# RWKV block with adaptive layer norm and top-two mixture of experts

A Trainium2 kernel in raw Bass, and a series of changes to it. Each change is traced through the code, then its result is given.

A first stage goes over NQ = 4 quarters of the 2048 token columns: layer norms, transposes, and the projections into `K`, `V` and `SR`. Then NG = 8 groups of 256 columns move through TURNS = 11 turns, so that in one turn the vector engine runs the recurrence of one group while the group before it gets its attention output and channel mix and two older groups pass through the gate and the experts. Expert buffers such as `HT`, `SL` and `H3V` have two halves chosen by `e % 2`, and the second part of each hidden product is made by Pool or, in the last turns, by the vector engine. `Steps` objects turn each named instruction into a semaphore count, and every engine waits for the count of the step it depends on. A range check on `K`, `w_v` and `u_v` selects `general_path`, a step-by-step recurrence, when the fast form is out of range.

## The inputs

The reference program's inputs, by name, type and shape:

~~~text
L0_attn_x: float32 [8, 256, 128]
L0_attn_time_decay: float32 [128]
L0_attn_time_first: float32 [128]
L0_attn_time_shift: float32 [1, 1, 128]
L0_attn_Wk: float32 [128, 128]
L0_attn_Wv: float32 [128, 128]
L0_attn_Wr: float32 [128, 128]
L0_attn_Wck: float32 [128, 512]
L0_attn_Wcv: float32 [512, 128]
L0_attn_Wcr: float32 [128, 128]
L0_attn_ln1_g: float32 [128]
L0_attn_ln1_b: float32 [128]
L0_attn_ln2_g: float32 [128]
L0_attn_ln2_b: float32 [128]
L0_ffn_w_gate: float32 [128, 8]
L0_ffn_w1: float32 [8, 128, 256]
L0_ffn_w3: float32 [8, 128, 256]
L0_ffn_w2: float32 [8, 256, 128]
L0_c: float32 [8, 128]
L0_wmod: float32 [128, 768]
~~~

## The kernel

This version passes the check below. Parts that the changes do not touch are left out, as marked.

~~~python
from contextlib import ExitStack
from itertools import chain
import concourse.bass as bass
from concourse import mybir
F32 = mybir.dt.float32
I32 = mybir.dt.int32
U32 = mybir.dt.uint32
ALU = mybir.AluOpType
ACT = mybir.ActivationFunctionType
AX_X = mybir.AxisListType.X
RMAX = bass.bass_isa.ReduceOp.max
P = 128
LN_EPS = 1e-5
MIN_GATE = 0.25
PP_START = -1e38
R_CAP = 2.0 ** 60
NOTHING = 1e-30
K_SAFE = 12.0
W_SAFE = 16.0
class Steps:
    def __init__(self, sem, names):
        self.sem, self.per = sem, len(names)
        self.at = {n: i + 1 for i, n in enumerate(names)}
        self.now = 0
    def value(self, group, name):
        return group * self.per + self.at[name]
    def step(self, name):
        assert self.at[name] == self.now % self.per + 1, name
        self.now += 1
        return 1
def first(g):
    return isinstance(g, int) and g == 0
def adaln_rwkv_moe(nc, x, time_decay, time_first, time_shift, Wk, Wv, Wr, Wck, Wcv, Wcr,
                   ln1_g, ln1_b, ln2_g, ln2_b, w_gate, w1, w3, w2, c, wmod, out):
    B, T, C = x.shape
    E, _, HID = w1.shape
    assert C == P and P % B == 0
    TS = P // B
    NT = T // TS
    GT = 2
    NG = NT // GT
    GS = GT * TS
    GN = GT * P
    N = B * T
    QT = 4
    NQ = NT // QT
    QN = QT * P
    FM = Wck.shape[1] // P
    HM = HID // P
    SLOTS = 2 * E
    LATE = 3
    FIRST_FULL = 4
    TURNS = NG + 3
    RP = 4
    with ExitStack() as ctx:
        def sb(name, shape, dt=F32):
            return ctx.enter_context(nc.sbuf_tensor(name, shape, dt))
        def pb(name):
            return ctx.enter_context(nc.psum_tensor(name, [P, 512], F32))
        def sem(name):
            return ctx.enter_context(nc.semaphore(name))
        def steps(name, names):
            return Steps(sem(name), names)
        X = sb("X", [P, NT, C])
        H = sb("H", [P, NT, C])
        HSh = sb("HSh", [P, B + N])
        K = sb("K", [P, N])
        V = sb("V", [P, N])
        SR = sb("SR", [P, N])
        Q = sb("Q", [P, N + B])
        YS = sb("YS", [P, N])
# ... lines 72 to 75 left out
        WK = sb("WK", [P, C])
        WV = sb("WV", [P, C])
        WR = sb("WR", [P, C])
        WCK = sb("WCK", [P, FM * P])
        WCV = sb("WCV", [P, FM, C])
        WCR = sb("WCR", [P, C])
        WG = sb("WG", [P, E])
        WMOD = sb("WMOD", [P, 6 * C])
        CB = sb("CB", [B, C])
        CSW = sb("CSW", [B, 1])
        CS = sb("CS", [B, C])
        CT = sb("CT", [P, P])
        MOD = sb("MOD", [P, 6, C])
        GSG = sb("GSG", [P, 2, C])
        GAB = sb("GAB", [P, 2, C])
        VEC = sb("VEC", [P, 8])
        w_v, u_v, g1_v, b1_v, g2_v, b2_v, sh_v = (VEC[:, i:i + 1] for i in range(7))
        UE = sb("UE", [P, 2])
        ident = sb("ident", [P, P])
        zero = sb("zero", [P, P])
        NHALF = sb("NHALF", [P, QT])
        IOTA = sb("IOTA", [P, E])
        STAT = sb("STAT", [P, 2, QT, 6])
        MV = sb("MV", [P, 2, QT, 2])
        VE = sb("VE", [P, 2, QT])
        RS = sb("RS", [P, 2, QT])
        XN = sb("XN", [P, QT, C])
        HN = sb("HN", [P, QT, C])
        KM = sb("KM", [P, NQ + 2])
        VA = sb("VA", [P, 2])
        KMM = sb("KMM", [P, 1])
        KMA = sb("KMA", [P, 1])
        FLAG = sb("FLAG", [P, 1], I32)
        REC = sb("REC", [P, 2, GS + 1, 6, B])
        RQ, RG, RR_, RBB, RU, RINV = range(6)
# ... lines 111 to 115 left out
        EB = sb("EB", [P, GS, B])
        EAA = sb("EAA", [P, GS, B])
        E2V = sb("E2V", [P, GS, B])
        DEN = sb("DEN", [P, GS, B])
        NUM = sb("NUM", [P, GS, B])
        RDEN = sb("RDEN", [P, GS, B])
        YY = sb("YY", [P, GN])
        AA = sb("AA", [P, GS + 1, B])
        ATT = sb("ATT", [P, GN])
# ... lines 125 to 127 left out
        RRT = sb("RRT", [P, GN])
        KR = sb("KR", [P, FM * GN])
        KQ = sb("KQ", [P, FM, GN])
        T1 = sb("T1", [P, GT, C])
        XA = sb("XA", [P, GT, C])
        XG = sb("XG", [P, GT, C])
# ... lines 134 to 136 left out
        LG = sb("LG", [P, GT, E])
        MX = sb("MX", [P, GT, 8])
        IX = sb("IX", [P, GT, 8], U32)
        IXF = sb("IXF", [P, GT, 2])
        DF = sb("DF", [P, GT])
        TH = sb("TH", [P, GT])
        PR = sb("PR", [P, GT, 2])
        WA = sb("WA", [P, 2, GT, E])
        WT = sb("WT", [P, GT, E])
        WE = sb("WE", [P, GT, E])
        SL = sb("SL", [P, 2, HM * GN])
        H3V = sb("H3V", [P, 2, GN])
        HT = sb("HT", [P, 2, HM, GN])
        YW = sb("YW", [P, 2, GT, C])
        ACC = sb("ACC", [P, GT, C])
        OG = sb("OG", [P, GT, C])
        OUT = sb("OUT", [P, GT, C])
# ... lines 154 to 219 left out
        def row(v):
            return v.rearrange("(p o) -> p o", o=1)
        def difference_cols(q):
            return max(GN + B, q * QN - B), (q + 1) * QN - B
        def last_part(g):
            return min(NQ - 1, -(-((g + 1) * GN + 2 * B) // QN) - 1) if isinstance(g, int) else NQ - 1
        def cols(g, n=GN):
            return bass.ds(g * n, n)
        def ranks(g):
            return bass.ds(g * GT, GT)
        def groups(t):
            def group(g):
                return g if not isinstance(g, int) or 0 <= g < NG else None
            return group(t), group(t - 1), group(t - 2), group(t - 3)
        def expert(t, j):
            _, _, gate, late = groups(t)
            return (late, E - LATE + j) if j < LATE else (gate, j - LATE)
        def ahead(t, j):
            _, _, gate, _ = groups(t)
            return expert(t, j + 1) if j + 1 < E else (gate, E - LATE)
        def second_half(g, e):
            last = (g - NG + 3) * E + e - (E - LATE) if isinstance(g, int) else -1
            return (m_last, last + 1) if last >= 0 else (m_second.sem, m_second.value(g, e))
        def tile3(ap):
            return ap.rearrange("p (t b) -> p t b", b=B)
# ... lines 245 to 264 left out
        def _(pool):
# ... lines 266 to 274 left out
            def deviations(q):
                pool.wait_ge(ln_dve.sem, ln_dve.value(q, "eps"))
                pool.tensor_tensor(RS[:, 0, :], VE[:, 0, :], NHALF[:], ALU.pow) \
                    .then_inc(ln_pool.sem, ln_pool.step("rs"))
            def deviations2(q):
                pool.wait_ge(ln2_dve.sem, ln2_dve.value(q, "eps"))
                pool.tensor_tensor(RS[:, 1, :], VE[:, 1, :], NHALF[:], ALU.pow) \
                    .then_inc(ln2_pool.sem, ln2_pool.step("rs"))
            def differences(q):
                c0, c1 = difference_cols(q)
                pool.wait_ge(ln_act.sem, ln_act.value(q, "k"))
                pool.tensor_tensor(YS[:, c0:c1], K[:, c0:c1], K[:, c0 + B:c1 + B], ALU.subtract) \
                    .then_inc(dk_pool.sem, dk_pool.step("dk"))
                pool.wait_ge(dk_pool.sem, dk_pool.value(q, "dk"))
                pool.tensor_scalar(YS[:, c0:c1], YS[:, c0:c1], -2.0 * K_SAFE, 2.0 * K_SAFE, ALU.max, ALU.min) \
                    .then_inc(dk_pool.sem, dk_pool.step("clip"))
# ... lines 291 to 300 left out
            def y_part(g):
                if not first(g):
                    pool.wait_ge(y_dve.sem, y_dve.value(g - 1, "y"))
                pool.wait_ge(ln_act.sem, ln_act.value(0 if first(g) else NQ - 1, "v"))
                pool.wait_ge(y_dve.sem, y_dve.value(g, "e2"))
                pool.tensor_tensor(F2V[:], F2[:], tile3(V[:, cols(g)]), ALU.mult).then_inc(y_pool.sem, y_pool.step("f2v"))
                pool.tensor_tensor(E2V[:], E2[:], tile3(V[:, cols(g)]), ALU.mult).then_inc(y_pool.sem, y_pool.step("e2v"))
                pool.wait_ge(y_dve.sem, y_dve.value(g, "eb"))
                pool.tensor_tensor(DEN[:], EB[:], E2[:], ALU.add).then_inc(y_pool.sem, y_pool.step("den"))
            def y_numerator(g):
                pool.wait_ge(y_dve.sem, y_dve.value(g, ("aa", B - 1)))
                pool.tensor_tensor(EAA[:], E1[:], AA[:, 0:GS, :], ALU.mult).then_inc(y_pool.sem, y_pool.step("ea"))
                pool.wait_ge(y_pool.sem, y_pool.value(g, "ea"))
                pool.tensor_tensor(NUM[:], EAA[:], E2V[:], ALU.add).then_inc(y_pool.sem, y_pool.step("num"))
            def hidden_half(g, e):
                if e >= 2:
                    pool.wait_ge(p_pe.sem, p_pe.value(g, e - 2))
                elif not first(g):
                    pool.wait_ge(p_pe.sem, p_pe.value(g - 1, E - 2 + e))
                pool.wait_ge(s_act.sem, s_act.value(g, ("silu", e)))
                pool.tensor_tensor(HT[:, e % 2, 1, :], SL[:, e % 2, GN:], H3V[:, e % 2, :], ALU.mult) \
                    .then_inc(m_second.sem, m_second.step(e))
            def a_ln2(g):
                pool.wait_ge(a_dve.sem, a_dve.value(g, "eps"))
                pool.tensor_tensor(RS[:, 0, 0:GT], VE[:, 0, 0:GT], NHALF[:, 0:GT], ALU.pow).then_inc(a_pool.sem, a_pool.step("rs"))
            def a_residual(g):
                pool.wait_ge(g_dve.sem, g_dve.value(g, "xa"))
                pool.tensor_tensor(XG[:], XA[:], gate_rows(0), ALU.mult).then_inc(g_pool.sem, g_pool.step("xg"))
                pool.wait_ge(g_pool.sem, g_pool.value(g, "xg"))
                pool.tensor_tensor(X[:, ranks(g), :], XG[:], X[:, ranks(g), :], ALU.add).then_inc(g_pool.sem, g_pool.step("xr"))
            def a_ln3(g):
                pool.wait_ge(g_dve.sem, g_dve.value(g, "eps3"))
                pool.tensor_tensor(RS[:, 1, 0:GT], VE[:, 1, 0:GT], NHALF[:, 0:GT], ALU.pow).then_inc(g_pool.sem, g_pool.step("rs3"))
# ... lines 334 to 342 left out
            def finish(g):
                pool.wait_ge(e_pool.sem, e_pool.value(g, f"a{E - 1}"))
                pool.tensor_tensor(OG[:], ACC[:], gate_rows(1), ALU.mult).then_inc(e_pool.sem, e_pool.step("og"))
                pool.wait_ge(e_pool.sem, e_pool.value(g, "og"))
                if not first(g):
                    pool.wait_ge(stored, g * (16 * GT))
                pool.tensor_tensor(OUT[:], OG[:], X[:, ranks(g), :], ALU.add).then_inc(e_pool.sem, e_pool.step("out"))
            def gate_rows(k):
                return GAB[:, k:k + 1, :].broadcast_to((P, GT, C))
# ... lines 352 to 378 left out
        def _(act):
# ... lines 380 to 396 left out
            act.activation(HSh[:, 0:B], zero[:, 0:B], ACT.Identity, bias=sh_v).then_inc(shift_set, 1)
            act.activation(UE[:, 0:1], u_v, ACT.Exp).then_inc(u_act.sem, u_act.step("u"))
            act.activation(UE[:, 1:2], u_v, ACT.Exp, scale=-1.0).then_inc(u_act.sem, u_act.step("iu"))
            def first_stage(q):
                act.wait_ge(ln_pe.sem, ln_pe.value(q, "t"))
                act.activation(HSh[:, bass.ds(q * QN + B, QN)], pA[:], ACT.Identity, bias=b1_v,
                                           scale=g1_v).then_inc(ln_act.sem, ln_act.step("hs"))
                act.wait_ge(ln_pe.sem, ln_pe.value(q, "k"))
                act.copy(K[:, cols(q, QN)], pH1[0][:]).then_inc(ln_act.sem, ln_act.step("k"))
                if q == 0:
                    act.wait_ge(dk_dve.sem, dk_dve.value(0, "clip"))
                    act.activation(Q[:, 0:GN + B], YS[:, 0:GN + B], ACT.Exp, bias=w_v).then_inc(q_act.sem, q_act.step("first"))
                act.activation(H3T[:, cols(q, QN)], pH1[0][:], ACT.Abs).then_inc(ln_act.sem, ln_act.step("abs_k"))
                act.wait_ge(ln_pe.sem, ln_pe.value(q, "v"))
                act.copy(V[:, cols(q, QN)], pH3[0][:]).then_inc(ln_act.sem, ln_act.step("v"))
                act.wait_ge(ln_pe.sem, ln_pe.value(q, "r"))
                act.activation(SR[:, cols(q, QN)], pH1[1][:], ACT.Tanh, scale=0.5).then_inc(ln_act.sem, ln_act.step("r"))
            def exponentials(q):
                c0, c1 = difference_cols(q)
                act.wait_ge(dk_pool.sem, dk_pool.value(q, "clip"))
                act.activation(Q[:, c0:c1], YS[:, c0:c1], ACT.Exp, bias=w_v).then_inc(q_act.sem, q_act.step(("q", q)))
            for q in range(NQ):
                first_stage(q)
# ... lines 420 to 440 left out
            def a_mix(g, i):
                if i == 0:
# ... lines 443 to 445 left out
                    act.activation(RRT[:], pA[:, 0:GN], ACT.Tanh, scale=0.5).then_inc(a_act.sem, a_act.step("rr"))
                half = slice(i * FM * GN // 2, (i + 1) * FM * GN // 2)
                act.wait_ge(a_pe.sem, a_pe.value(g, f"kk{i}"))
                act.activation(KR[:, half], (pB, pC)[i][:], ACT.Relu).then_inc(a_act.sem, a_act.step(f"re{i}"))
                act.wait_ge(a_act.sem, a_act.value(g, f"re{i}"))
                kq = KQ[:, i * FM // 2:(i + 1) * FM // 2, :].rearrange("p m n -> p (m n)")
                act.activation(kq, KR[:, half], ACT.Square).then_inc(a_act.sem, a_act.step(f"sq{i}"))
            def a_h3(g):
                act.wait_ge(g_pe.sem, g_pe.value(g, "t_h3"))
                act.copy(H3S[:], pB[:, 0:GN]).then_inc(g_act.sem, g_act.step("h3s"))
                act.copy(H3T[:, cols(g)], pB[:, 0:GN]).then_inc(g_act.sem, g_act.step("h3t"))
            def a_gate(g):
                act.wait_ge(g_dve.sem, g_dve.value(g, "df"))
                act.activation(TH[:], DF[:], ACT.Tanh, scale=0.5).then_inc(g_act.sem, g_act.step("th"))
            def silu(g, e):
                if e >= 2:
                    act.wait_ge(m_first.sem, m_first.value(g, e - 2))
                    act.wait_ge(*second_half(g, e - 2))
                elif not first(g):
                    act.wait_ge(m_first.sem, m_first.value(g - 1, E - 2 + e))
                    act.wait_ge(*second_half(g - 1, E - 2 + e))
                act.wait_ge(h_pe.sem, h_pe.value(g, e))
                act.copy(H3V[:, e % 2, :], pH3[e % 2][:, GN:]).then_inc(s_act.sem, s_act.step(("h3", e)))
                act.activation(SL[:, e % 2], pH1[e % 2][:], ACT.Silu).then_inc(s_act.sem, s_act.step(("silu", e)))
            def weigh(g, e):
                if e >= 2:
                    act.wait_ge(e_pool.sem, e_pool.value(g, f"a{max(e - 2, 1)}"))
                elif not first(g):
                    act.wait_ge(e_pool.sem, e_pool.value(g - 1, f"a{E - 2 + e}"))
                act.wait_ge(p_pe.sem, p_pe.value(g, e))
                if e == 0:
                    act.wait_ge(we_dve.sem, we_dve.value(g, "we"))
                for n in range(GT):
                    act.activation(YW[:, e % 2, n], pY[:, n * C:(n + 1) * C], ACT.Copy, scale=WE[:, n, e:e + 1]) \
                        .then_inc(w_act.sem, w_act.step((e, n)))
            def turn(t):
                _, att, gate, late = groups(t)
                for slot in range(SLOTS):
                    if slot == 3 and gate is not None:
                        a_h3(gate)
                    if slot == 6 and gate is not None:
                        a_gate(gate)
                    if slot == 7 and att is not None:
                        a_hs2(att)
                    g, e = expert(t, slot // 2) if slot % 2 else ahead(t, slot // 2)
# ... lines 491 to 504 left out
        def _(dve):
            def wait_apart(semaphore, value):
                dve.wait_ge(semaphore, value)
                if not isinstance(value, int):
                    dve.sem_inc(passed, 1)
            def modulation():
                dve.wait_ge(mod_pe.sem, mod_pe.value(0, "first"))
                dve.tensor_scalar(MOD[:, 1, :], pH3[1][:, C:2 * C], 1.0, None, ALU.add) \
                    .then_inc(mod_dve.sem, mod_dve.step("sa"))
                dve.tensor_copy(MOD[:, 0, :], pH3[1][:, 0:C]).then_inc(mod_dve.sem, mod_dve.step("ca"))
                dve.wait_ge(mod_dve.sem, mod_dve.value(0, "ca"))
# ... lines 516 to 542 left out
            def stats(q):
                yield from part_stats(q, 0, lambda n: X[:, q * QT + n, :], ln_dve)
# ... lines 545 to 557 left out
            def normed(q):
                dve.wait_ge(ln2_pool.sem, ln2_pool.value(q, "rs"))
                if not first(q):
                    dve.wait_ge(ln_pe.sem, ln_pe.value(q - 1, "t"))
                for n in range(QT):
                    dve.tensor_scalar(HN[:, n, :], H[:, q * QT + n, :], MV[:, 1, n, 0:1], RS[:, 1, n:n + 1],
                                      ALU.subtract, ALU.mult).then_inc(ln2_dve.sem, ln2_dve.step(("n", n)))
                    yield
            def first_difference():
                dve.wait_ge(ln_act.sem, ln_act.value(0, "k"))
                dve.tensor_tensor(YS[:, 0:GN + B], K[:, 0:GN + B], K[:, B:GN + 2 * B], ALU.subtract) \
                    .then_inc(dk_dve.sem, dk_dve.step("dk"))
                dve.wait_ge(dk_dve.sem, dk_dve.value(0, "dk"))
                dve.tensor_scalar(YS[:, 0:GN + B], YS[:, 0:GN + B], -2.0 * K_SAFE, 2.0 * K_SAFE, ALU.max, ALU.min) \
                    .then_inc(dk_dve.sem, dk_dve.step("clip"))
            def largest_k(q):
                dve.wait_ge(ln_act.sem, ln_act.value(q, "abs_k"))
                dve.tensor_reduce(KM[:, q:q + 1], H3T[:, q * QN:(q + 1) * QN], AX_X, ALU.max) \
                    .then_inc(kmax_dve.sem, kmax_dve.step(("km", q)))
                yield
            def range_check():
                dve.scalar_tensor_tensor(VA[:], VEC[:, 0:2], -1.0, VEC[:, 0:2], ALU.mult, ALU.max) \
                    .then_inc(kmax_dve.sem, kmax_dve.step("wu"))
                yield
                dve.wait_ge(kmax_dve.sem, kmax_dve.value(0, "wu"))
                dve.tensor_scalar(KM[:, NQ:NQ + 2], VA[:], K_SAFE / W_SAFE, None, ALU.mult) \
                    .then_inc(kmax_dve.sem, kmax_dve.step("um"))
                yield
                dve.wait_ge(kmax_dve.sem, kmax_dve.value(0, "um"))
                dve.tensor_reduce(KMM[:], KM[:], AX_X, ALU.max).then_inc(kmax_dve.sem, kmax_dve.step("max"))
                yield
            def choose_path():
                dve.wait_ge(kmax_all, 1)
                dve.tensor_scalar(FLAG[:], KMA[:], K_SAFE, None, ALU.is_gt).then_inc(kmax_dve.sem, kmax_dve.step("flag"))
                dve.wait_ge(kmax_dve.sem, kmax_dve.value(0, "flag"))
                outside = dve.value_load(FLAG[0:1, 0:1])
                dve.wait_ge(ln_act.sem, ln_act.value(NQ - 1, "v"))
                dve.wait_ge(q_act.sem, q_act.value(0, ("q", NQ - 1)))
                with dve.If(outside > 0):
                    general_path()
            def rest_of_first_stage():
                dve.wait_ge(x_rest, 16 * (NT - QT))
                yield from stats(1)
                for q in range(1, NQ):
                    yield from modulated(q)
                    if q + 1 < NQ:
                        yield from stats(q + 1)
                    yield from largest_k(q - 1)
                    yield from normed(q)
            dve.memset(REC[:, 0, 0, :, :], 0.0).then_inc(wkv_start.sem, wkv_start.step("z"))
            dve.memset(AA[:, 0, :], 0.0).then_inc(wkv_start.sem, wkv_start.step("aa"))
            dve.wait_ge(wkv_start.sem, wkv_start.value(0, "z"))
            dve.memset(REC[:, 0, 0, RG, :], 1.0).then_inc(wkv_start.sem, wkv_start.step("g"))
            dve.memset(REC[:, 0, 0, RBB, :], 1.0).then_inc(wkv_start.sem, wkv_start.step("bb"))
            dve.memset(REC[:, 0, 0, RINV, :], 1e30).then_inc(wkv_start.sem, wkv_start.step("inv"))
            def wkv_steps(g, half, s0, s1, side):
                for s in range(s0, s1):
                    if s > 0 or first(g):
                        was, now = REC[:, half, s], REC[:, half, s + 1]
                    else:
                        was, now = REC[:, 1 - half, GS], REC[:, half, 1]
                    if s > 0:
                        dve.wait_ge(wkv.sem, wkv.value(g, ("g", s - 1)))
                    elif first(g):
                        dve.wait_ge(wkv_start.sem, wkv_start.value(0, "q"))
                    else:
                        dve.wait_ge(wkv.sem, wkv.value(g - 1, ("g", GS - 1)))
                    u2 = was[:, RU:RU + 1, :].broadcast_to((P, 2, B))
                    dve.scalar_tensor_tensor(now[:, RR_:RBB + 1, :], u2, 1.0, was[:, RQ:RG + 1, :],
                                             ALU.add, ALU.mult).then_inc(wkv.sem, wkv.step(("rb", s)))
                    if s == 0:
                        dve.wait_ge(q_act.sem, q_act.value(0, "first" if first(g) else ("q", last_part(g))))
                        dve.tensor_copy(REC[:, half, 1:, RQ, :], tile3(Q[:, bass.ds(g * GN + B, GN)])) \
                            .then_inc(wkv.sem, wkv.step("q"))
# ... lines 632 to 634 left out
                    dve.scalar_tensor_tensor(now[:, RU, :], now[:, RR_, :], R_CAP, now[:, RBB, :],
                                             ALU.min, ALU.mult).then_inc(wkv.sem, wkv.step(("u", s)))
                    dve.reciprocal(now[:, RINV, :], now[:, RR_, :]).then_inc(wkv.sem, wkv.step(("inv", s)))
                    if s == 0:
                        last = REC[:, 0 if first(g) else 1 - half, 0 if first(g) else GS, RG:]
                        dve.tensor_copy(REC[:, half, 0, RG:], last).then_inc(wkv.sem, wkv.step("carry"))
                    else:
                        next(side, None)
# ... lines 643 to 645 left out
                    next(side, None)
            def y_records(g, half):
                before, r_inv = REC[:, half, 0:GS, RR_, :], REC[:, half, 0:GS, RINV, :]
                if first(g):
                    dve.wait_ge(u_act.sem, u_act.value(0, "iu"))
                else:
                    dve.wait_ge(y_pool.sem, y_pool.value(g - 1, "num"))
                dve.wait_ge(wkv.sem, wkv.value(g, ("g", GS - 1)))
                dve.tensor_scalar(F1[:], before, 1.0, None, ALU.min).then_inc(y_dve.sem, y_dve.step("f1"))
                yield
                dve.tensor_scalar(F2[:], r_inv, 1.0, None, ALU.min).then_inc(y_dve.sem, y_dve.step("f2"))
                yield
                dve.tensor_scalar(E1[:], before, UE[:, 1:2], 1.0, ALU.mult, ALU.min).then_inc(y_dve.sem, y_dve.step("e1"))
                yield
                dve.tensor_scalar(E2[:], r_inv, UE[:, 0:1], 1.0, ALU.mult, ALU.min).then_inc(y_dve.sem, y_dve.step("e2"))
                yield
                dve.wait_ge(y_dve.sem, y_dve.value(g, "e1"))
                dve.tensor_tensor(EB[:], E1[:], REC[:, half, 0:GS, RBB, :], ALU.mult).then_inc(y_dve.sem, y_dve.step("eb"))
                yield
            def y_scan(g):
# ... lines 666 to 674 left out
            def y_reciprocal(g):
                dve.wait_ge(y_pool.sem, y_pool.value(g, "den"))
                piece = GS // RP
                for i in range(RP):
                    dve.reciprocal(RDEN[:, i * piece:(i + 1) * piece, :], DEN[:, i * piece:(i + 1) * piece, :]) \
                        .then_inc(y_dve.sem, y_dve.step(("rden", i)))
                    yield
            def y_att(g):
                if not first(g):
                    dve.wait_ge(y_dve.sem, y_dve.value(g - 1, "att"))
                dve.wait_ge(y_dve.sem, y_dve.value(g, ("rden", RP - 1)))
                dve.wait_ge(y_pool.sem, y_pool.value(g, "num"))
                dve.tensor_tensor(tile3(YY[:]), NUM[:], RDEN[:], ALU.mult).then_inc(y_dve.sem, y_dve.step("y"))
                yield
                dve.tensor_copy(AA[:, 0, :], AA[:, GS, :]).then_inc(y_dve.sem, y_dve.step("carry"))
                yield
                dve.wait_ge(y_dve.sem, y_dve.value(g, "y"))
                if first(g):
                    dve.wait_ge(ln_act.sem, ln_act.value(0, "r"))
                else:
                    dve.wait_ge(a_pe.sem, a_pe.value(g - 1, "t_att"))
# ... lines 696 to 709 left out
            def xr(g):
                return lambda n: X[:, bass.ds(g * GT + n, 1), :].rearrange("p o c -> p (o c)")
# ... lines 712 to 720 left out
            def a_x2(g):
                dve.wait_ge(a_pool.sem, a_pool.value(g, "rs"))
                for n in range(GT):
                    dve.tensor_scalar(X2N[:, n, :], X1[:, n, :], MV[:, 0, n, 0:1], RS[:, 0, n:n + 1],
                                                 ALU.subtract, ALU.mult).then_inc(a_dve.sem, a_dve.step(("n", n)))
                    yield
# ... lines 727 to 738 left out
            def a_stats3(g):
                wait_apart(g_pool.sem, g_pool.value(g, "xr"))
                yield from norm(g, xr(g), 1, g_dve, "st3", "ag3", "eps3")
            def a_n3(g):
                dve.wait_ge(g_dve.sem, g_dve.value(g, "eps3"))
                for n in range(GT):
                    dve.scalar_tensor_tensor(N3[:, n, :], xr(g)(n), MV[:, 1, n, 0:1], MOD[:, 4, :],
                                             ALU.subtract, ALU.mult).then_inc(g_dve.sem, g_dve.step(("n3", n)))
                    yield
# ... lines 748 to 788 left out
            def weights_in(g):
                if not first(g):
                    dve.wait_ge(w_act.sem, w_act.value(g - 1, (E - 1, GT - 1)))
                dve.wait_ge(g_dve.sem, g_dve.value(g, "wt"))
                dve.tensor_copy(WE[:], WT[:]).then_inc(we_dve.sem, we_dve.step("we"))
                yield
            def hidden_half(g, e, both):
                if e >= 2:
                    dve.wait_ge(p_pe.sem, p_pe.value(g, e - 2))
                elif not first(g):
                    dve.wait_ge(p_pe.sem, p_pe.value(g - 1, E - 2 + e))
                dve.wait_ge(s_act.sem, s_act.value(g, ("silu", e)))
                dve.tensor_tensor(HT[:, e % 2, 0, :], SL[:, e % 2, 0:GN], pH3[e % 2][:, 0:GN], ALU.mult) \
                    .then_inc(m_first.sem, m_first.step(e))
                yield
                if both:
                    dve.tensor_tensor(HT[:, e % 2, 1, :], SL[:, e % 2, GN:], H3V[:, e % 2, :], ALU.mult) \
                        .then_inc(m_last, 1)
                    yield
            def side_work(t, half, slot):
                _, att, gate, _ = groups(t)
                if att is not None:
                    if first(att) and slot == 1:
                        yield from largest_k(NQ - 1)
                        yield from range_check()
                    if first(att) and slot == 3:
                        choose_path()
                    if slot == (3 if first(att) else 0):
                        yield from y_records(att, 1 - half)
                    if slot == (4 if first(att) else 2):
                        yield from y_scan(att)
                    if slot == (5 if first(att) else 3):
                        yield from y_reciprocal(att)
                    if slot == (7 if first(att) else 4):
                        yield from y_att(att)
                    if slot == (9 if first(att) else 5):
                        yield from a_x1(att)
                    if slot == (11 if first(att) else 7):
                        yield from a_x2(att)
                    if slot == (15 if first(att) else 12):
                        yield from a_mixed(att)
                    if slot == (15 if first(att) else 14):
                        yield from a_stats3(att)
                        yield from a_n3(att)
                if gate is not None:
                    if slot == 1:
                        yield from a_h3(gate)
                    if slot == 5:
                        yield from a_top2(gate)
                    if slot == 7:
                        yield from a_weights(gate)
                        yield from weights_in(gate)
            def turn(t, half):
                rec, _, _, _ = groups(t)
                side = iter(())
# ... lines 844 to 854 left out
            def general_path():
                count = [0]
                per = 17
                dve.memset(sPP[:], PP_START)
                dve.memset(sAA[:], 0.0)
                dve.memset(sBB[:], 1.0).then_inc(slow_copy, 1)
                dve.wait_ge(slow_copy, 1)
                dve.sem_clear(slow_copy)
                with dve.Fori(0, T) as t:
                    kt, vt = K[:, cols(t, B)], V[:, cols(t, B)]
                    def link(ins):
                        count[0] += 1
                        ins.then_inc(slow_dve, 1)
                        if count[0] == per:
                            wait_apart(slow_dve, t * per + count[0])
                        else:
                            dve.wait_ge(slow_dve, t * per + count[0])
                    link(dve.tensor_tensor(sM[:], sPP[:], kt, ALU.max))
                    link(dve.scalar_tensor_tensor(sP[:], kt, u_v, sPP[:], ALU.add, ALU.max))
                    link(dve.tensor_tensor(sD[:, 0], sPP[:], sP[:], ALU.subtract))
                    link(dve.scalar_tensor_tensor(sD[:, 1], kt, u_v, sP[:], ALU.add, ALU.subtract))
                    link(dve.tensor_tensor(sD[:, 2], sPP[:], sM[:], ALU.subtract))
                    link(dve.tensor_tensor(sD[:, 3], kt, sM[:], ALU.subtract))
                    link(dve.tensor_scalar(sT[:, 8], sM[:], w_v, None, ALU.add))
                    dve.wait_ge(slow_act, t * 2 + 1)
                    link(dve.tensor_tensor(sT[:, 0:2], sE[:, 0:4:2], sAA[:].rearrange("p (o b) -> p o b", o=1)
                                           .broadcast_to((P, 2, B)), ALU.mult))
                    link(dve.tensor_tensor(sT[:, 2:4], sE[:, 1:4:2], vt.rearrange("p (o b) -> p o b", o=1)
                                           .broadcast_to((P, 2, B)), ALU.mult))
                    link(dve.tensor_tensor(sT[:, 4:6], sE[:, 0:4:2], sBB[:].rearrange("p (o b) -> p o b", o=1)
                                           .broadcast_to((P, 2, B)), ALU.mult))
                    link(dve.tensor_tensor(sT[:, 0], sT[:, 0], sT[:, 2], ALU.add))
                    link(dve.tensor_tensor(sAA[:], sT[:, 1], sT[:, 3], ALU.add))
                    link(dve.tensor_tensor(sT[:, 6], sT[:, 4], sE[:, 1], ALU.add))
                    link(dve.reciprocal(sT[:, 7], sT[:, 6]))
                    link(dve.tensor_tensor(vt, sT[:, 0], sT[:, 7], ALU.mult))
                    link(dve.tensor_tensor(sBB[:], sT[:, 5], sE[:, 3], ALU.add))
                    dve.wait_ge(slow_act, t * 2 + 2)
                    link(dve.tensor_tensor(sPP[:], sT[:, 8], sL[:], ALU.add))
                    assert count[0] == per
                dve.memset(REC[:], NOTHING).then_inc(slow_copy, 1)
                dve.memset(Q[:], NOTHING).then_inc(slow_copy, 1)
                dve.memset(UE[:], 1.0).then_inc(slow_copy, 1)
                dve.wait_ge(slow_copy, 3)
                for field, value in ((RG, 1.0), (RBB, 1.0), (RINV, 1.0 / NOTHING)):
                    for half in range(2):
                        dve.memset(REC[:, half, :, field, :], value).then_inc(slow_copy, 1)
                dve.wait_ge(slow_copy, 9)
            dve.wait_ge(pool_const.sem, pool_const.value(0, "rest"))
            dve.wait_ge(x_first, 16 * QT)
            for _ in stats(0):
                pass
            modulation()
            for _ in chain(modulated(0), normed(0)):
                pass
            rest_of_modulation()
            first_difference()
            dve.wait_ge(q_act.sem, q_act.value(0, "first"))
            dve.wait_ge(wkv_start.sem, wkv_start.value(0, "inv"))
            dve.tensor_copy(REC[:, 0, 0, RQ, :], Q[:, 0:B]).then_inc(wkv_start.sem, wkv_start.step("q"))
            side = rest_of_first_stage()
            wkv_steps(0, 0, 0, GS, side)
            for _ in side:
                pass
# ... lines 919 to 926 left out
        def _(pe):
# ... lines 928 to 938 left out
            def first_stage(q):
                if not first(q):
                    pe.wait_ge(ln_act.sem, ln_act.value(q - 1, "r"))
                for n in range(QT):
                    pe.wait_ge(ln2_dve.sem, ln2_dve.value(q, ("n", n)))
                    ins = pe.transpose(pA[:, n * P:(n + 1) * P], HN[:, n, :], ident[:])
                ins.then_inc(ln_pe.sem, ln_pe.step("t"))
                pe.wait_ge(ln_act.sem, ln_act.value(q, "hs"))
                for w, p, name in ((WK, pH1[0], "k"), (WV, pH3[0], "v"), (WR, pH1[1], "r")):
                    pe.matmul(p[:], w[:], HSh[:, cols(q, QN)], start=True, stop=True).then_inc(ln_pe.sem, ln_pe.step(name))
            first_stage(0)
            with pe.Fori(1, NQ) as q:
# ... lines 951 to 954 left out
            pe.wait_ge(mod_dve.sem, mod_dve.value(0, "rest"))
            pe.wait_ge(ln_act.sem, ln_act.value(NQ - 1, "r"))
            def to_tokens(src, dst):
                for n in range(GT):
                    ins = pe.transpose(dst[:, n * P:(n + 1) * P], src(n), ident[:])
                return ins
            def a_att(g):
                if not first(g):
                    pe.wait_ge(g_dve.sem, g_dve.value(g - 1, "t1"))
                pe.wait_ge(y_dve.sem, y_dve.value(g, "att"))
                to_tokens(lambda n: ATT[:, n * P:(n + 1) * P], pA).then_inc(a_pe.sem, a_pe.step("t_att"))
            def a_x2(g):
                pe.wait_ge(a_dve.sem, a_dve.value(g, ("n", GT - 1)))
                to_tokens(lambda n: X2N[:, n, :], pA).then_inc(a_pe.sem, a_pe.step("t_x2"))
            def a_mix(g):
                pe.wait_ge(a_act.sem, a_act.value(g, "hs2"))
                for n in range(GT):
                    ins = pe.matmul(pA[:, n * C:(n + 1) * C], HS2[:, n * P:(n + 1) * P], WCR[:], start=True, stop=True)
                ins.then_inc(a_pe.sem, a_pe.step("rr"))
                if not first(g):
                    pe.wait_ge(g_dve.sem, g_dve.value(g - 1, "lg"))
                a_half(0)
            def a_half(i):
                for m in range(FM // 2):
                    f = i * FM // 2 + m
                    ins = pe.matmul((pB, pC)[i][:, m * GN:(m + 1) * GN], WCK[:, f * P:(f + 1) * P], HS2[:, 0:GN],
                                    start=True, stop=True)
                ins.then_inc(a_pe.sem, a_pe.step(f"kk{i}"))
            def a_kv(g):
                pe.wait_ge(a_act.sem, a_act.value(g, "rr"))
                for n in range(GT):
                    for f in range(FM):
                        if n == 0 and f in (0, FM // 2):
                            pe.wait_ge(a_act.sem, a_act.value(g, "sq0" if f == 0 else "sq1"))
                        ins = pe.matmul(pA[:, n * C:(n + 1) * C], KQ[:, f, n * P:(n + 1) * P], WCV[:, f, :],
                                        start=(f == 0), stop=(f == FM - 1))
                ins.then_inc(a_pe.sem, a_pe.step("kv"))
            def a_h3(g):
                pe.wait_ge(g_dve.sem, g_dve.value(g, ("h3", GT - 1)))
                to_tokens(lambda n: H3[:, n, :], pB).then_inc(g_pe.sem, g_pe.step("t_h3"))
            def a_logits(g):
                pe.wait_ge(g_act.sem, g_act.value(g, "h3s"))
                for n in range(GT):
                    ins = pe.matmul(pC[:, n * E:(n + 1) * E], H3S[:, n * P:(n + 1) * P], WG[:], start=True, stop=True)
                ins.then_inc(g_pe.sem, g_pe.step("logits"))
            def hidden(g, e):
                if e == 0:
                    pe.wait_ge(g_act.sem, g_act.value(g, "h3t"))
                if e >= 2:
                    pe.wait_ge(m_first.sem, m_first.value(g, e - 2))
                    pe.wait_ge(*second_half(g, e - 2))
                elif not first(g):
                    pe.wait_ge(m_first.sem, m_first.value(g - 1, E - 2 + e))
                    pe.wait_ge(*second_half(g - 1, E - 2 + e))
                for w, p in ((W1, pH1[e % 2]), (W3, pH3[e % 2])):
                    for m in range(HM):
                        ins = pe.matmul(p[:, m * GN:(m + 1) * GN], w[:, e, m * P:(m + 1) * P], H3T[:, cols(g)],
                                        start=True, stop=True)
                ins.then_inc(h_pe.sem, h_pe.step(e))
            def project(g, e):
                pe.wait_ge(m_first.sem, m_first.value(g, e))
                pe.wait_ge(*second_half(g, e))
                if e >= 1:
                    pe.wait_ge(w_act.sem, w_act.value(g, (e - 1, GT - 1)))
                elif not first(g):
                    pe.wait_ge(w_act.sem, w_act.value(g - 1, (E - 1, GT - 1)))
                for n in range(GT):
                    for m in range(HM):
                        ins = pe.matmul(pY[:, n * C:(n + 1) * C], HT[:, e % 2, m, n * P:(n + 1) * P], W2[:, e, m, :],
                                        start=(m == 0), stop=(m == HM - 1))
                ins.then_inc(p_pe.sem, p_pe.step(e))
            def turn(t):
                _, att, gate, _ = groups(t)
                for slot in range(SLOTS):
                    if slot == 4 and gate is not None:
                        a_logits(gate)
                    if slot == 7 and att is not None:
                        a_x2(att)
                    g, e = expert(t, slot // 2) if slot % 2 else ahead(t, slot // 2)
                    if g is not None:
                        if slot % 2:
                            project(g, e)
                        else:
                            hidden(g, e)
                    if slot == 2 and gate is not None:
                        a_h3(gate)
                    if slot == 4 and att is not None:
                        a_att(att)
                    if slot == 8 and att is not None:
                        a_mix(att)
                    if slot == 9 and att is not None:
# ... lines 1046 to 1054 left out
_INS = ['L0_attn_x', 'L0_attn_time_decay', 'L0_attn_time_first', 'L0_attn_time_shift', 'L0_attn_Wk', 'L0_attn_Wv',
        'L0_attn_Wr', 'L0_attn_Wck', 'L0_attn_Wcv', 'L0_attn_Wcr', 'L0_attn_ln1_g', 'L0_attn_ln1_b', 'L0_attn_ln2_g',
        'L0_attn_ln2_b', 'L0_ffn_w_gate', 'L0_ffn_w1', 'L0_ffn_w3', 'L0_ffn_w2', 'L0_c', 'L0_wmod']
_OUTS = [((8, 256, 128), 'float32')]
def kernel(**inputs):
# ... lines 1060 to 1065 left out
    for name in _INS:
        a = _np.ascontiguousarray(inputs[name])
        arrays[f"in_{name}_dram"] = a
        args.append(nc.dram_tensor(f"in_{name}_dram", a.shape, _mybir.dt.from_np(a.dtype), kind="ExternalInput").ap())
    for i, (shape, dtype) in enumerate(_OUTS):
        dt = _mybir.dt.from_np(_np.dtype(dtype))
        args.append(nc.dram_tensor(f"out_{i}_dram", shape, dt, kind="ExternalOutput").ap())
# ... lines 1073 to 1077 left out
~~~

## The check

Each version is built for the chip and then run in the instruction-level simulator with its race detector on. The run must end, and the outputs must be finite and agree with the reference within bounds. A version can fail by a data race (a PSUM bank conflict among them), a semaphore race, a deadlock, NaN or inf, wrong values, a read of memory that it has not written, or a refusal by the build. The simulator fills memory that was never written with NaN and refuses most reads of bytes that still belong to an earlier tile.

## Change 1, to the kernel above

~~~diff
--- before.py
+++ after.py
@@ -1013,7 +1013,7 @@
                 ins.then_inc(h_pe.sem, h_pe.step(e))
             def project(g, e):
                 pe.wait_ge(m_first.sem, m_first.value(g, e))
-                pe.wait_ge(*second_half(g, e))
+                pe.wait_ge(m_second.sem, m_second.value(g, e))
                 if e >= 1:
                     pe.wait_ge(w_act.sem, w_act.value(g, (e - 1, GT - 1)))
                 elif not first(g):
~~~

The change makes `project` on the tensor engine wait on `m_second` for every group and expert, where it had waited on the pair that `second_half` returns. Two things are to be checked: whether `m_second` reaches `m_second.value(g, e)` for every expert that `project` handles, and whether `HT[:, e % 2, 1, :]` is fully written before the matmuls into `pY` read it.

`m_second.step(e)` stands on one printed line, in Pool's `hidden_half`, one step per expert. `second_half` computes `last = (g - NG + 3) * E + e - (E - LATE)`; with `NG` = 8 it first reaches 0 at group 5, expert E - 3, in turn 8. From there the second part is the vector engine's: its `both` branch writes it and adds to `m_last`. Pool's count therefore ends at 5E + (E - 3) = 6E - 3. `project(5, E - 3)` now asks for `m_second.value(5, E - 3)` = 5E + (E - 2) = 6E - 2.

For every expert with `last` below 0, the wait still counts Pool's write of `HT[:, e % 2, 1, :]`, so the matmuls read a full buffer. For expert E - 3 of group 5 the write lands and `m_last` becomes 1, but `project` does not look there.

The tensor engine stands, so `p_pe` stays at 6E - 3. `weigh(5, E - 3)` on the scalar engine and `hidden_half(5, E - 1)` on the vector engine both need 6E - 2 from it. No engine left can add to `m_second`: a deadlock.

Verdict: it deadlocks.

Result: the version deadlocked.

~~~text
DeadlockException: Deadlock detected!
simulate(): machine quiescent with 7 timeline(s) still parked — deadlock:
  The program has branches, so an instruction said to be still to come may never run.
  Core 0: PE is stuck at I-4973 (EventSemaphore, just before kernel.py:1023): m_second (Sem147) is 45 and must be >= 46. Everything found on this core that adds to it has run; PL I-470 (TensorTensor, kernel.py:321) is the last in program order.
  Core 0: PL is stuck at I-490 (EventSemaphore, just before kernel.py:342): w_act (Sem145) is 90 and must be >= 92. ACT I-1026 (Activation, kernel.py:479) would add 1, but ACT is stuck at it; 37 more instructions would add to it.
[cut]
~~~

## Change 2, to the kernel above

~~~diff
--- before.py
+++ after.py
@@ -591,9 +591,9 @@
                 dve.tensor_scalar(FLAG[:], KMA[:], K_SAFE, None, ALU.is_gt).then_inc(kmax_dve.sem, kmax_dve.step("flag"))
                 dve.wait_ge(kmax_dve.sem, kmax_dve.value(0, "flag"))
                 outside = dve.value_load(FLAG[0:1, 0:1])
-                dve.wait_ge(ln_act.sem, ln_act.value(NQ - 1, "v"))
-                dve.wait_ge(q_act.sem, q_act.value(0, ("q", NQ - 1)))
                 with dve.If(outside > 0):
+                    dve.wait_ge(ln_act.sem, ln_act.value(NQ - 1, "v"))
+                    dve.wait_ge(q_act.sem, q_act.value(0, ("q", NQ - 1)))
                     general_path()
             def rest_of_first_stage():
                 dve.wait_ge(x_rest, 16 * (NT - QT))
@@ -808,7 +808,7 @@
             def side_work(t, half, slot):
                 _, att, gate, _ = groups(t)
                 if att is not None:
-                    if first(att) and slot == 1:
+                    if first(att) and slot == 2:
                         yield from largest_k(NQ - 1)
                         yield from range_check()
                     if first(att) and slot == 3:
~~~

The change moves `choose_path`'s waits on `ln_act` and `q_act` inside the `If`, and starts `largest_k(NQ - 1)` and `range_check` at slot 2 instead of slot 1. Two things are to be checked: whether later accesses to `V` and `Q` are ordered by other waits when the `If` is skipped, and whether all of `range_check` is issued before `choose_path` waits on `kmax_all` at slot 3.

`ln_act` has five steps per quarter (hs, k, abs_k, v, r). Pool's `y_part` reads `V` after its own wait: count 4 for the first group, whose columns 0 to 255 lie in quarter 0, and count 19, the last quarter's "v", for every other. `Q` is copied in `wkv_steps` after `q_act` at "first" or `("q", last_part(g))`. For group 1, `last_part` is 1; columns 264 to 519 lie below 1016, where `difference_cols(1)` ends. None of these readers leans on the waits in `choose_path`. When the branch is taken, both waits still precede the first write of `general_path`.

The first group is `att` in turn 1, where `gate` is None. No other branch of `side_work` matches slot 2 there, so the four yielded pieces, one of `largest_k` and three of `range_check`, stand alone in it, as they did in slot 1. Slot 2 precedes slot 3, and `kmax_dve.step("flag")` asserts that "max" was stepped before. The reduction is issued before the wait on `kmax_all`, and the order holds.

Verdict: it passes the check.

Result: the version passed the check.

## Change 3, on top of change 2

~~~diff
--- before.py
+++ after.py
@@ -808,7 +808,7 @@
             def side_work(t, half, slot):
                 _, att, gate, _ = groups(t)
                 if att is not None:
-                    if first(att) and slot == 2:
+                    if first(att) and slot == 1:
                         yield from largest_k(NQ - 1)
                         yield from range_check()
                     if first(att) and slot == 3:
~~~

The change starts `largest_k(NQ - 1)` and `range_check` for the first group at slot 1 instead of slot 2, leaving `choose_path` at slot 3 with its two waits inside the `If`. Two things are to be checked: whether the `abs_k` results in `H3T` are complete when `largest_k` reads them, and whether accesses to `V` and `Q` remain ordered when the `If` is not taken.

`largest_k(3)` reduces `H3T[:, 1536:2048]`. The scalar engine writes those columns with `ACT.Abs` and steps "abs_k", third of the five `ln_act` steps per quarter, so the count is 18. The wait for 18 is the first line of `largest_k` itself, so it moves with the read to slot 1. The scalar engine gets there without any later vector work: `normed(3)` belongs to `rest_of_first_stage`, which is used up within group 0's recurrence. The next writer of `H3T`, `a_h3(0)`, comes in turn 2 and touches only columns 0 to 255.

With the branch not taken, the vector engine skips both waits and writes neither `V` nor `Q`. Pool reads `V` in `y_part` behind its own `ln_act` wait, count 4 for group 0 and 19 for the rest. The vector engine copies `Q` in `wkv_steps` behind "first" for group 0 and behind `("q", last_part(g))` for the rest, which is `("q", 3)` when `g` is a register. The scalar engine's writes are thus complete before each read. With the branch taken, both waits stand ahead of `general_path`. Each access has its ordering wait.

Verdict: it passes the check.

Result: the version passed the check.
